# A change to a kernel

A Trainium2 kernel in raw Bass. Each change is traced through the code before it is run; then its result is given, and at the end why.

## The inputs

From the reference program:

~~~python
kernel_name = 'mk_decoder_preln_d2_seqx_r8_6d664f'
~~~

The reference program's inputs, by name, type and shape:

~~~text
x: float32 [2, 512, 128]
ctx_768: float32 [2, 77, 96]
L0_attn_cons_vec: float32 [16]
L0_attn_Wq: float32 [128, 128]
L0_attn_bq: float32 [128]
L0_attn_Wk: float32 [128, 128]
L0_attn_bk: float32 [128]
L0_attn_Wv: float32 [128, 128]
L0_attn_bv: float32 [128]
L0_attn_cg_W: float32 [128, 16]
L0_attn_cg_b: float32 [16]
L0_attn_am_W: float32 [16, 16]
L0_attn_am_b: float32 [16]
L0_attn_ca_Win: float32 [128, 384]
L0_attn_ca_bin: float32 [384]
L0_attn_ca_Wout: float32 [128, 128]
L0_attn_ca_bout: float32 [128]
L0_attn_mc_Win: float32 [128, 384]
L0_attn_mc_bin: float32 [384]
L0_attn_mc_Wout: float32 [128, 128]
L0_attn_mc_bout: float32 [128]
L0_attn_Wo: float32 [128, 128]
L0_attn_bo: float32 [128]
L0_xattn_Wq: float32 [128, 128]
L0_xattn_bq: float32 [128]
L0_xattn_Wk: float32 [96, 128]
L0_xattn_bk: float32 [128]
L0_xattn_Wv: float32 [96, 128]
L0_xattn_bv: float32 [128]
L0_xattn_Wo: float32 [128, 128]
L0_xattn_bo: float32 [128]
L0_ffn_centroids: float32 [8, 128]
L0_ffn_routing_bias: float32 [8]
L0_ffn_Wfc_r: float32 [8, 512, 128]
L0_ffn_Wproj_r: float32 [8, 128, 512]
L0_ffn_Wfc_sh: float32 [2, 512, 128]
L0_ffn_Wproj_sh: float32 [2, 128, 512]
L1_attn_qkv_w: float32 [384, 128]
L1_attn_qkv_b: float32 [384]
L1_attn_proj_w: float32 [128, 128]
L1_attn_proj_b: float32 [128]
L1_xattn_Wq: float32 [128, 128]
L1_xattn_bq: float32 [128]
L1_xattn_Wk: float32 [96, 128]
L1_xattn_bk: float32 [128]
L1_xattn_Wv: float32 [96, 128]
L1_xattn_bv: float32 [128]
L1_xattn_W1: float32 [128, 256]
L1_xattn_b1: float32 [256]
L1_xattn_W2: float32 [256, 128]
L1_xattn_b2: float32 [128]
L1_ffn_Wg: float32 [16, 128]
L1_ffn_W1: float32 [16, 128, 128]
L1_ffn_W2: float32 [16, 64, 128]
L1_ffn_Ws1: float32 [128, 256]
L1_ffn_Ws2: float32 [128, 128]
~~~

## The kernel

This version passes the check below. Parts that the changes do not touch are left out, as marked.

~~~python
from contextlib import ExitStack
import numpy as np
import concourse.bass as bass
from concourse import mybir
F32 = mybir.dt.float32
BF16 = mybir.dt.bfloat16
F32R = mybir.dt.float32r
ALU = mybir.AluOpType
ACT = mybir.ActivationFunctionType
AX = mybir.AxisListType
P = 128
D = 128
NB, S = 2, 512
# ... lines 14 to 23 left out
class Sems:
    def __init__(self, nc, ctx):
        self.nc, self.ctx, self.made = nc, ctx, {}
# ... lines 27 to 32 left out
class Chain:
    def __init__(self, eng, sem):
        self.eng, self.sem, self.n = eng, sem, 0
# ... lines 36 to 39 left out
class LayerNorm:
    def __init__(self, K, tag, banks=(0, 1)):
        self.K, self.tag, self.banks = K, tag, banks
        self.stats_done = K.sem(f"{tag}_stats_done")
        self.aggr_done = K.sem(f"{tag}_aggr_done")
        self.std_ready = K.sem(f"{tag}_std_ready")
        self.rstd_ready = K.sem(f"{tag}_rstd_ready")
        self.xn_ready = K.sem(f"{tag}_xn_ready")
        self.turned = K.sem(f"{tag}_turned")
        self.h_ready = K.sem(f"{tag}_h_ready")
        self.h_by_dve = K.sem(f"{tag}_h_by_dve")
    def table(self, act):
        K, nc = self.K, self.K.nc
        nc.scalar.activation(K.warm[:, :], K.eps[:, :], ACT.Sqrt)
    def stats(self, dve, b):
        K, nc = self.K, self.K.nc
# ... lines 56 to 61 left out
        K, nc = self.K, self.K.nc
# ... lines 63 to 70 left out
        K, nc = self.K, self.K.nc
# ... lines 72 to 78 left out
        K, nc = self.K, self.K.nc
# ... lines 80 to 83 left out
    def evacuate(self, act, b, bank=None):
        K, nc = self.K, self.K.nc
        bank = self.banks[b] if bank is None else bank
# ... lines 87 to 92 left out
    def turn(self, pe, b, bank=None):
        K, nc = self.K, self.K.nc
        bank = self.banks[b] if bank is None else bank
# ... lines 96 to 107 left out
class Job:
    stride = None
    def __init__(self, q, k, v, rows, heads, hd, b, key_tiles, q0, k0, out, scale, width, mparts, after=()):
        self.q, self.k, self.v, self.rows = q, k, v, rows
        self.heads, self.hd, self.b, self.key_tiles, self.q0, self.k0 = heads, hd, b, key_tiles, q0, k0
        self.out, self.scale, self.width, self.mparts = out, scale, width, mparts
        self.after = after
        self.after_v = self.after_b = ()
        self.G = len(heads)
        self.keys = sum(n for _, n in key_tiles)
        self.stride = self.stride or self.keys
        if self.keys > 512 // self.G:
            self.a_blocks = [([qt], [[j], [j + 1]]) for j in range(0, self.G, 2) for qt in range(TPB)]
        else:
            self.a_blocks = [([qt, qt + 1], [list(range(self.G))] * 2) for qt in range(0, TPB, 2)]
        self.units = [(kt, j) for kt in range(len(key_tiles)) for j in range(self.G)]
# ... lines 124 to 129 left out
    def max_rows(self, part):
        row, h0 = self.rows + part, self.heads[0]
        return self.by_tile(self.q[row:row + 1, h0:h0 + self.G, :].rearrange("r h t -> r (h t)"))
# ... lines 133 to 137 left out
class PairJob(Job):
    SIDE, STEP, PARTS = 64, 8, 6
    def columns(self, heads, tile, mx):
        pair = heads[0][0] // 2
        return mx[:, tile, pair:self.G:self.G // 2]
# ... lines 143 to 148 left out
    def max_rows(self, part):
        pair = self.heads[0] // 2
        return self.by_tile(self.q[self.PARTS + self.STEP * part::self.SIDE, pair:pair + self.G // 2, :]
                            .rearrange("r h t -> r (h t)"))
class CrossJob(Job):
# ... lines 154 to 161 left out
    def products(self, heads, q0):
        g = self.heads[0] // 4
        return [(0, self.G * CTX_PAD, self.q[:, g, q0:q0 + P], self.k[:, g, :, self.k0:self.k0 + CTX_PAD])]
class StripJob(Job):
    def __init__(self, q, k, v, strip, b, out, scale, mparts, first=0, count=4):
        super().__init__(q, k, v, 32, list(range(4 * strip + first, 4 * strip + first + count)), 8, b, KEY_TILES, b * S,
                         b * S, out, scale, 32, mparts)
        self.strip, self.first = strip, first
# ... lines 170 to 175 left out
    def max_rows(self, part):
        row = 32 * self.first + 8 * (3 - self.strip) + part
        return self.by_tile(self.q[row:row + 32 * (self.G - 1) + 1:32, self.strip, self.q0:self.q0 + S])
class Attention:
# ... lines 180 to 184 left out
    A_BANK, B_BANK, O_BANK = 0, 4, 7
    def __init__(self, K, tag, jobs, lead, lead_blocks, probs, osb, negmax, prologue=(), extras=None, held=(), evacuate_on_vector=False,
                 busy=(0, 0, 7), within=0):
        self.evacuate_on_vector, self.within = evacuate_on_vector, within
        self.K, self.jobs, self.lead, self.lead_blocks = K, jobs, lead, lead_blocks
# ... lines 190 to 203 left out
        for u, job in enumerate(jobs):
            self.landed_at.append(32 + (self.landed_at[u - lead - 1] if u > lead else 0))
# ... lines 206 to 208 left out
        for u, job in enumerate(jobs):
# ... lines 210 to 212 left out
            for i, (kt, j) in enumerate(job.units):
                self.unit_at[u, i] = g
                g += 1
                if j == job.G - 1:
                    self.group_end.append((g - 1, u, kt))
# ... lines 218 to 220 left out
        extras = extras or {}
        self.order = list(prologue)
        self._schedule(extras, held)
        self.order = [x for step in self.order for x in (step, *extras.get(("after", step), []))]
        self._keep_busy(*busy)
        self.free_at, self.count, self.bank_of, uses = {}, {}, {}, []
        for step in self.order:
            read = self.read_when(step)
            if read:
# ... lines 230 to 232 left out
                uses.append(read)
# ... lines 234 to 239 left out
        return self.counted(self.misc_read) if step[0] in "MT" else None
    def _schedule(self, extras, held):
        order, jobs = self.order, self.jobs
        todo, late = list(self.group_end), []
        g = 0
        def flush(upto, jobs_to=len(jobs)):
            for at, step in [x for x in late if x[0] <= upto]:
                order.append(step)
                late.remove((at, step))
            while todo and todo[0][0] <= upto - self.V_LAG and todo[0][1] < jobs_to:
                _, u, kt = todo.pop(0)
                order.append(("V", u, kt))
                if kt == len(jobs[u].key_tiles) - 1:
                    order.append(("E", u, 0))
                    late.append((upto + self.T_LAG, ("T", u, 0)))
        starts = [0, *held, len(jobs)]
        for first, end in zip(starts, starts[1:]):
# ... lines 257 to 265 left out
            for n, (u, i) in enumerate(units):
# ... lines 267 to 269 left out
                while issued < wanted:
                    v, at = blocks[issued]
                    order.append(("A", v, at))
# ... lines 273 to 281 left out
                if u in whole:
                    order.append(("M", u, 0))
                    whole = []
                order.append(("B", u, i))
# ... lines 286 to 292 left out
    def _keep_busy(self, first, each, bank):
        order, count, ramp = [], first, first > 0
        for step in self.order:
            ramp = (ramp or step[0] == "K") and step[0] != "V"
            if step[0] == "A" and ramp:
                order += [("K", count, bank)] if count else []
                count = each
            order.append(step)
        self.order = order
    def mx(self, u):
        G = self.jobs[u].G
        return self.max_columns(u).rearrange("p (j t) -> p t j", j=G)
    def max_columns(self, u):
        return self.negmax[:, u % (self.lead + 1), 0:TPB * self.jobs[u].G]
    def slot_free(self, pe, step):
        before = self.free_at[step][0]
# ... lines 309 to 312 left out
    def extra_tensor(self, pe, step):
        pass
# ... lines 315 to 320 left out
    def tensor(self, pe):
        K, nc, ps = self.K, self.K.nc, self.K.ps
        for step in self.order:
            kind, u, i = step
            if kind == "K":
                keep_busy(K, i, u)
                continue
            if kind not in "AMBVET":
                self.extra_tensor(pe, step)
                continue
            job = self.jobs[u]
            if kind == "A":
                tiles, heads = job.a_blocks[i]
                n = self.a_at[u, i]
                if i == 0:
                    for s, value in job.after:
                        pe.wait_ge(s, value)
                self.slot_free(pe, step)
                keep_busy(K, self.bank_of[step], self.within)
# ... lines 340 to 346 left out
            elif kind == "M":
                pe.wait_ge(self.a_max_done, self.a_at[u, len(job.a_blocks) - 1] + 1)
                self.slot_free(pe, step)
                nc.tensor.transpose(ps[0:TPB * job.G, self.bank_of[step], 0:P], self.max_columns(u), K.ident[:, :]) \
# ... lines 351 to 365 left out
            elif kind == "V":
# ... lines 367 to 374 left out
                for j in range(job.G):
                    slot = g[j] % self.P_SLOTS
                    last = nc.tensor.matmul(
                        ps[job.width * j:job.width * (j + 1), self.O_BANK, :],
# ... lines 379 to 381 left out
            elif kind == "T":
                pe.wait_ge(self.o_evacuated, u + 1)
                self.slot_free(pe, step)
                rows = job.G * job.width
# ... lines 386 to 389 left out
    def vector(self, dve):
        nc, ps = self.K.nc, self.K.ps
        turned = 0
        for step in self.order:
# ... lines 394 to 398 left out
            if kind == "A":
# ... lines 400 to 408 left out
                else:
                    scores = scores.rearrange("p b (j k) -> p b j k", k=job.stride)[:, :, :, 0:job.keys]
                    maxima = self.mx(u)[:, tiles[0]:tiles[1] + 1, 0:job.G]
# ... lines 412 to 414 left out
            elif kind == "M":
                dve.wait_ge(self.m_first_part, u + 1)
                part = job.mparts[0:TPB * job.G, u % (self.lead + 1), :, :]
                first = part[:, 0, :] if part.dtype == BF16 else as_f32(part[:, 0, :])
                nc.vector.tensor_tensor(part[:, 1, :], ps[0:TPB * job.G, self.bank_of[step], 0:P], first, ALU.subtract) \
                    .then_inc(self.misc_read, 1)
            elif kind == "E" and self.evacuate_on_vector:
# ... lines 422 to 424 left out
                rows = job.G * job.width
                nc.vector.tensor_copy(self.osb[0:rows, u % 2, :], ps[0:rows, self.O_BANK, :])                     .then_inc(self.o_evacuated, 1)
            elif kind == "T":
# ... lines 428 to 430 left out
                hd, G, w = job.hd, job.G, job.width
                tile = ps[:, self.bank_of[step], 0:TPB * G * w].rearrange("p (t j w) -> p t j w", t=TPB, w=w)
                inv = self.K.inv[:, 0:TPB * G].rearrange("p (t j) -> p t j", t=TPB)
# ... lines 434 to 438 left out
                out = job.out[:, t0:t0 + TPB, h0 * hd:(h0 + G) * hd].rearrange("p t (j d) -> p t j d", d=hd)
                nc.vector.tensor_tensor(out, tile[:, :, :, 0:hd], inv.unsqueeze(3).broadcast_to([P, TPB, G, hd]),
                                        ALU.mult).then_inc(self.misc_read, 1)
    def scalar(self, act):
        nc, ps = self.K.nc, self.K.ps
        for step in self.order:
# ... lines 445 to 457 left out
                nc.scalar.activation(self.probs[0:size, g % self.P_SLOTS, :],
                                     ps[0:size, self.B_BANK + g % self.B_SLOTS, :],
                                     ACT.Exp, scale=scale).then_inc(self.probs_ready, 1)
            elif kind == "M":
                slot = u % (self.lead + 1)
                act.wait_ge(self.m_turned, u + 1)
                if u > self.lead:
                    act.wait_ge(self.m_landed[slot], self.landed_at[u - self.lead - 1])
                nc.scalar.copy(job.mparts[0:TPB * job.G, slot, 0, :], ps[0:TPB * job.G, self.bank_of[step], 0:P]) \
                    .then_inc(self.m_first_part, 1)
            elif kind == "E" and not self.evacuate_on_vector:
                act.wait_ge(self.pv_done, self.pv_at[u, len(job.key_tiles) - 1] + 1)
                if u >= 2:
                    act.wait_ge(self.o_turned, u - 1)
                rows = job.G * job.width
                nc.scalar.copy(self.osb[0:rows, u % 2, :], ps[0:rows, self.O_BANK, :]).then_inc(self.o_evacuated, 1)
    def sync(self, sp):
        for step in self.order:
            kind, u, i = step
            if kind not in "AMBVET":
                self.extra_sync(sp, step)
                continue
            if kind != "M":
                continue
            job = self.jobs[u]
            slot = u % (self.lead + 1)
            sp.wait_ge(self.misc_read, self.m_count(u))
            for part in range(2):
                dst, src = job.max_rows(part), job.mparts[0:TPB * job.G, slot, part, :]
                if src.dtype == F32R:
                    dst, src = as_f32(dst), as_f32(src)
                sp.dma_start(dst, src).then_inc(self.m_landed[slot], 16)
class Stacks:
    def __init__(self, K, tag, items, slots, bufs, bank):
        self.K, self.items, self.slots, self.bank = K, items, slots, bank
        self.full, self.rest, self.parts = bufs
        self.projected = K.sem(f"{tag}_projected")
        self.gate_done = K.sem(f"{tag}_gate_done")
        self.f_by_act = K.sem(f"{tag}_f_by_act")
        self.f_by_dve = K.sem(f"{tag}_f_by_dve")
        self.part1_done = K.sem(f"{tag}_part1_done")
        self.rest_done = K.sem(f"{tag}_rest_done")
        self.part2_done = K.sem(f"{tag}_part2_done")
        self.part3_done = K.sem(f"{tag}_part3_done")
        self.v_done = K.sem(f"{tag}_v_done")
        self.cut = [n for n, it in enumerate(items) if it["kind"] in "qk"]
        self.stacked = [K.sem(f"{tag}_stacked{i}") for i in range(len(self.cut))]
    def number(self, n, test):
        return sum(bool(test(it)) for it in self.items[:n + 1])
    def _m(self, n):
        return self.cut.index(n)
    def read_when(self, n):
        it = self.items[n]
        if it["kind"] == "v":
            return self.v_done, self.number(n, lambda x: x["kind"] == "v")
        if it["kind"] == "gate":
            return self.gate_done, self.number(n, lambda x: x["kind"] == "gate")
        if it.get("gated"):
            return self.f_by_dve, self.number(n, lambda x: x.get("gated"))
        return self.part1_done, self._m(n) + 1
    def stacked_when(self, n):
        parts = self.items[n]["parts"]
        return self.stacked[self._m(n)], 16 * parts * (parts + 1) // 2
    def v_when(self, n):
# ... lines 522 to 533 left out
        K, nc, it = self.K, self.K.nc, self.items[n]
        bank = self.bank(n)
# ... lines 536 to 544 left out
        K, nc, it = self.K, self.K.nc, self.items[n]
# ... lines 546 to 572 left out
        K, nc, it = self.K, self.K.nc, self.items[n]
        bank = self.bank(n)
# ... lines 575 to 620 left out
    def loads(self, n):
# ... lines 622 to 628 left out
        for size in range(count, 0, -1):
            for part in range(size):
                at = row + hd * (part if it["kind"] == "q" else size - 1 - part)
                places.append((part, it["stack"][at:at + hd, :, it["s0"]:it["s0"] + it["cols"]]))
# ... lines 633 to 666 left out
class Region:
    SIZE = 49152
    def __init__(self, sb):
        self.sb, self.users = sb, 0
# ... lines 671 to 685 left out
def attention_buffers(sb, tag, where):
    return (sb("probs_" + tag, [P, Attention.P_SLOTS, 512], F32, where), sb("osb_" + tag, [P, 2, 512], F32, where),
            sb("negmax_" + tag, [P, 5, TPB * 4], F32, where))
# ... lines 689 to 692 left out
def keep_busy(K, bank, count):
    for _ in range(count):
        K.nc.tensor.matmul(K.ps[:, bank, 3 * P:4 * P], K.squares[:, 0, :], K.squares[:, 1, :], start=True, stop=True,
                           skip_group_check=True)
def turn_tiles(nc, pe, K, src, bank0, ready, sem, first=0, count=NT):
# ... lines 698 to 712 left out
def decoder_kernel(nc, A, out):
    ctx = ExitStack()
    with ctx:
        K = Kernel()
        K.nc = nc
        K.sem = Sems(nc, ctx)
        def sb(name, shape, dt=F32, where=ctx):
            return where.enter_context(nc.sbuf_tensor(name, shape, dt))
        K.ps = ctx.enter_context(nc.psum_tensor("ps", [P, 8, 512], F32))
        K.x_tok = sb("x_tok", [P, NT, D])
        K.h_ft = sb("h_ft", [P, NB * S])
        K.xn = sb("xn", [P, NT, D])
        K.stats = sb("stats", [P, NT, 6])
        K.mv = sb("mv", [P, NT, 2])
        K.std = sb("std", [P, 2, NT])
        K.eps = sb("eps", [P, 1])
        K.warm = sb("warm", [P, 1])
        K.ident = sb("ident", [P, P])
        K.inv = sb("inv", [P, 64])
        K.by_strip = sb("columns_by_strip", [P, len(COLUMNS)])
        K.gate = sb("gate", [P, HALF])
# ... lines 734 to 742 left out
        K.squares = squares_sb
# ... lines 744 to 790 left out
        Q = QuantTiles(K, sb)
        X = CrossTiles(K, sb, W, row, y_ft)
        with ExitStack() as st:
            experts_gelu(K, sb, st, W, A, routing_b, wfc, wproj, h2, ffn0_loaded, nc, Q, X, weights, columns_sb, wide, ft_a, col, row,
                         (w1, w2, ws1, ws2, xw1, xw2), rest_loaded, first_sems)
        experts_sems = sorted(set(K.sem.made) - set(keep))
        with ExitStack() as st:
            outputs = quantised_attention(K, sb, st, row, Q, tok_a, ft_a, nc, quant_tiles, experts_sems)
        hid, up2, h2_last = silu_tiles
        tail = HeadsTail(K, sb, col, row, tok_a, ft_a, xw1, xw2, cross_tiles[0], h2_last, up2, (w1, ws1), rest_loaded,
                         W["L1_ffn_Wg"])
        ready = SiluConstants(K, sb)
        with ExitStack() as st:
            cross_attention_heads(K, sb, st, W, X, tok_a, nc, cross_tiles[1:], tail, ready, outputs)
        with ExitStack() as st:
            experts_silu(K, sb, st, W, w2, ws2, out, nc, Q, hid, tail, ready)
CAUSAL_W = 0.7
META_W = (0.9 - 0.8) / 0.2 * 0.3
class GatedAttention(Attention):
    lead_growth = 4
    FILL_BANK = 6
    def __init__(self, K, stk, stk_prologue, bufs, jobs, lead, prologue, extras, held, W, col, row, wide):
        self.wide = wide
        self.own_bank = {wide.TURN: 4, wide.Q: 5, wide.SCORES: 7}
        self.stk, self.stk_prologue, self.W, self.col, self.row = stk, stk_prologue, W, col, row
        self.tok_a, self.tok_b, self.ft_a, self.c_ft = bufs[3:]
        self.mix_read_act = K.sem("mix_read_act")
        self.mix_read_dve = K.sem("mix_read_dve")
        self.mix_ready = K.sem("mix_ready")
        self.mix_step = K.sem("mix_step")
# ... lines 821 to 827 stand in the diff
        for s in self.mixes:
            steps += (s[0], s[2]) in (("C", 1), ("D", 1))
            self.step_at[s] = steps
    def read_when(self, step):
        kind, u, i = step
        if kind == "P" and u >= self.stk_prologue:
            return self.stk.read_when(u)
        if kind in "CD":
            return self.counted(self.mix_read_act if i == 0 else self.mix_read_dve)
        if kind == "X":
            return None if i in self.own_bank else self.wide.freed(u, i)
        return super().read_when(step)
    def read(self, step):
        return self.free_at[step][1]
    def last_turned(self, eng, b, meta):
        u = max(n for n, j in enumerate(self.jobs) if j.b == b and j.meta == meta)
        eng.wait_ge(*self.free_at["T", u, 0][1])
    def extra_tensor(self, pe, step):
        K, nc, ps, bank = self.K, self.K.nc, self.K.ps, self.bank_of.get(step)
        kind, b, i = step
        if kind == "P":
            if b >= self.stk_prologue:
                self.slot_free(pe, step)
            if b == self.stk_prologue:
                pe.wait_ge(*self.late_loaded)
            if b == 7:
                self.ln.wait_half(pe, 1)
            if self.stk.items[b].get("meta") is not None:
                pe.wait_ge(self.c_ready, self.stk.items[b]["meta"] + 1)
            self.stk.pe_project(pe, b)
            if b == self.stk_prologue - 1:
                self.ln.turn(pe, 1)
        if kind == "W":
            pe.wait_ge(*self.read(("D", b, 0)))
            nc.tensor.matmul(ps[:, self.FILL_BANK, :], self.W["L0_attn_mc_Wout"][:, :],
                             self.ft_a[:, b * S:(b + 1) * S], start=True, stop=True).then_inc(self.wide.n["meta_done"], 1)
        if kind == "X":
            if bank is not None:
                self.slot_free(pe, step)
            self.wide.tensor(pe, b, i, self.own_bank.get(i, bank))
        if kind not in "CD":
            return
        half = slice(b * S, (b + 1) * S)
        self.slot_free(pe, step)
        if i == 0 or (kind, i) == ("C", 2):
            self.last_turned(pe, b, kind == "D")
            src = self.tok_b if i == 0 else self.tok_a
            for t in range(TPB):
                last = nc.tensor.transpose(ps[:, bank, t * P:(t + 1) * P], src[:, b * TPB + t, :], K.ident[:, :])
        elif i == 1:
            pe.wait_ge(*self.read((kind, b, 0)))
            w = self.W["L0_attn_ca_Wout" if kind == "C" else "L0_attn_mc_Wout"]
            last = nc.tensor.matmul(ps[:, bank, :], w[:, :], self.ft_a[:, half], start=True, stop=True)
        else:
            pe.wait_ge(self.c_ready, NB + b + 1)
            for t in range(TPB):
                last = nc.tensor.matmul(ps[:, bank, t * P:(t + 1) * P],
                                        self.ft_a[:, b * S + t * P:b * S + (t + 1) * P],
                                        self.W["L0_attn_Wo"][:, :], start=True, stop=True, skip_group_check=True)
        last.then_inc(self.mix_ready, 1)
    def extra_scalar(self, act, step):
        kind, b, i = step
        if kind == "P":
            self.stk.act_first(act, b)
        elif kind == "Q":
# ... lines 893 to 906 left out
        elif kind in "CD" and i == 0:
# ... lines 908 to 913 left out
        K, nc = self.K, self.K.nc
        kind, b, i = step
# ... lines 916 to 921 left out
        if kind not in "CD" or i == 0:
# ... lines 923 to 952 left out
        K, nc, stk = self.K, self.K.nc, self.stk
# ... lines 954 to 966 left out
        kind, n, _ = step
# ... lines 968 to 972 left out
def gated_attention(K, sb, st, A, W, col, row, packed, tok_a, ft_a, w_ident, x_loaded, w_loaded, gated_tiles, wide, wfc, wproj,
# ... lines 974 to 989 left out
    def q_or_k(kind, w, b, stack, hd, parts, h=None, **more):
        weights, bias = W["L0_attn_" + w][:, :], "L0_attn_" + w.replace("W", "b")
        items.append(dict(kind=kind, w=weights, sides=PAIR_SIDES if parts == 3 else 1,
                          bias=(col_at if parts == 3 else col)[bias], h=h or K.h_ft, t0=b * S, cols=S, s0=0,
                          stack=stack[:, b, :, :], hd=hd, parts=parts, **more))
    def v_of(w, b, v, hd, h=None, **more):
        items.append(dict(kind="v", w=W["L0_attn_" + w][:, :], bias=row["L0_attn_" + w.replace("W", "b")],
# ... lines 997 to 999 left out
    for b in range(NB):
        q_or_k("k", "Wk", b, k16, 8, 3, step=8, filled=(made_k, 1))
        items.append(dict(kind="gate", w=W["L0_attn_cg_W"][:, :], bias=gate_bias[:, :], h=K.h_ft, t0=b * S,
# ... lines 1003 to 1012 left out
    PROLOGUE, PROLOGUE_CUTS = 4, 2
    stk = Stacks(K, "stk0", items, 2, stack_buffers(sb, "0", 2, st),
                 lambda n: 2 + n if n < PROLOGUE else att.bank_of["P", n, 0])
    def jobs_of(kind, b, first):
# ... lines 1017 to 1021 left out
        for g, count in groups:
# ... lines 1023 to 1030 left out
            out.append(job)
        return out
    jobs = []
# ... lines 1034 to 1038 left out
    def item_steps(first, n, at, extras, gap=2):
        for i in range(n):
            extras.setdefault(2 * (at + gap * i), []).append(("P", first + i, 0))
            extras.setdefault(2 * (at + gap * i + 1), []).append(("Q", first + i, 0))
            extras.setdefault(2 * (at + gap * i + 2), []).append(("R", first + i, 0))
    extras = {}
    item_steps(4, 3, 1, extras)
    item_steps(7, 4, 12, extras)
    item_steps(11, 3, 40, extras)
    for i in range(3):
        extras.setdefault(2 * (46 + i), []).append(("C", 0, i))
    item_steps(14, 3, 50, extras)
    for at, step in ((168, ("C", 1, 0)), (170, ("C", 1, 1)), (172, ("C", 1, 2)), (174, ("P", 17, 0)),
                     (175, ("P", 18, 0))):
        extras.setdefault(at, []).append(step)
    held = 15
    extras["held", held] = [("Q", 17, 0), ("Q", 18, 0), ("R", 17, 0), ("R", 18, 0), ("P", 19, 0)] + [("D", 0, 0), ("D", 0, 1), ("D", 0, 2), ("K", 8, 7)]
    extras["end"] = [("D", 1, 0)]
    prologue = [("P", n, 0) for n in range(PROLOGUE)]
    last_gated = max(u for u, j in enumerate(jobs) if j.out is tok_a)
    extras["after", ("E", last_gated, 0)] = [("F", last_gated, 0), ("F", last_gated, 1)]
    X = WideCross
    extras.setdefault(100, []).append(("X", 0, X.KV))
    extras["held", held] += [("X", 0, X.NORM)]
    extras["after", ("A", held, 1)] = [("X", 0, X.TURN)]
    extras["after", ("A", held, 3)] = [("X", 0, X.Q)]
    extras["after", ("A", held + 1, 1)] = [("X", 0, X.SCORES)]
    extras["after", ("M", held + 1, 0)] = [("K", 4, 3)]
    for at, step in ((178, X.PROBS), (182, X.VALUES), (186, X.OUT), (191, X.STATS2)):
        extras.setdefault(at, []).append(("X", 0, step))
    extras["after", ("E", len(jobs) - 1, 0)] = [("X", 0, X.TURN2)]
    extras["after", ("T", len(jobs) - 1, 0)] = [("X", 0, X.LOW), ("X", 0, X.RAW)]
# ... lines 1071 to 1076 stand in the diff
        tile, name = ((wfc, "L0_ffn_Wfc"), (wproj, "L0_ffn_Wproj"))[i]
        act.dma_start(tile[:, :, :], A[name]).then_inc(ffn0_loaded, 16)
    att.load_experts = load_experts
    att.experts_loaded = ffn0_loaded
    ln = LayerNorm(K, "ln0")
    x_second = K.sem("x_second")
    gate_ready, gate_sum = K.sem("gate_ready"), K.sem("gate_sum")
    late_loaded = K.sem("late_loaded")
    att.ln = ln
    jobs[0].after = [*jobs[0].after, (ln.h_by_dve, 1)]
    att.cleared = (made_v, 5)
    att.late_loaded = (late_loaded, 16 * (len(packed) - 3))
    FIRST_BUSY = 22
    squares = packed[0][0]
    x_tiles = A["x"].rearrange("b (t p) d -> p (b t) d", p=P)
    def whole(tile):
        return tile[:, :] if len(tile.shape) == 2 else tile[:, :, :]
    with nc.Block() as block:
        @block.sync
        def _(sp):
            sp.dma_start(K.x_tok[:, 0:TPB, :], x_tiles[:, 0:TPB, :]).then_inc(x_loaded, 16)
            sp.dma_start(squares[:, 0:FIRST_SQUARES, :], A["squares"][:, 0:FIRST_SQUARES, :]).then_inc(w_loaded, 16)
            for tile, name in packed[1:4]:
                src = A[name] if tile.shape[0] == A[name].shape[0] else A[name].broadcast_to(list(tile.shape))
                sp.dma_start(whole(tile), src).then_inc(w_loaded, 16)
            sp.dma_start(squares[:, FIRST_SQUARES:, :], A["squares"][:, FIRST_SQUARES:, :]).then_inc(late_loaded, 16)
            for tile, name in packed[4:]:
                src = A[name] if tile.shape[0] == A[name].shape[0] else A[name].broadcast_to(list(tile.shape))
                sp.dma_start(whole(tile), src).then_inc(late_loaded, 16)
            att.sync(sp)
        @block.scalar
        def _(act):
# ... lines 1109 to 1116 left out
            att.scalar(act)
# ... lines 1118 to 1135 left out
        def _(pe):
            pe.wait_ge(w_ident, 3)
            for _ in range(FIRST_BUSY):
                nc.tensor.matmul(K.ps[:, att.FILL_BANK, 3 * P:4 * P], K.ident[:, :], K.ident[:, :], start=True, stop=True,
# ... lines 1140 to 1147 left out
            keep_busy(K, att.FILL_BANK, 4)
            ln.wait_half(pe, 0)
            att.tensor(pe)
        @block.vector
        def _(dve):
# ... lines 1153 to 1164 left out
            att.vector(dve)
def attention_block(nc, att):
    with nc.Block() as block:
        @block.sync
        def _(sp):
            att.sync(sp)
        @block.scalar
        def _(act):
            att.scalar(act)
        @block.tensor
        def _(pe):
            att.tensor(pe)
        @block.vector
        def _(dve):
            att.vector(dve)
# ... lines 1180 to 1190 left out
class WideCross:
# ... lines 1192 to 1194 left out
    def __init__(self, K, sb, W, col, row, y_ft, tok_a, ft_a, h2, wfc, routing_b):
        self.wfc, self.routing_b = wfc, routing_b
        self.first = sb("first_expert", [P, 2, 512], F32R)
        self.raw, self.biased = sb("raw", [P, NT, self.EXPERTS]), sb("biased", [P, NT, self.EXPERTS])
        self.K, self.W, self.col, self.row, self.y_ft = K, W, col, row, y_ft
        self.tok_a, self.ft_a, self.h2 = tok_a, ft_a, h2
        self.k = sb("k_all", [P, NB * CTX_LEN])
        self.v = sb("v_all", [CTX_LEN, NB, D])
        self.red = sb("red_all", [P, 3, NT])
        self.ln, self.ln2 = LayerNorm(K, "ln1"), LayerNorm(K, "ln2")
        self.n = {x: K.sem("x0_" + x) for x in (
            "kv_done", "k_out", "v_out", "q_done", "q_out", "s_done", "max_done", "shifted", "exp_done", "sum_done",
            "inverted", "normed", "turned", "p_out", "o_done", "o_out", "bias_added", "y_done", "added", "h_high",
            "h_low", "residual", "raw_done", "raw_out", "biased", "w_high", "w_low", "meta_done")}
# ... lines 1209 to 1221 left out
        K, nc, n, W = self.K, self.K.nc, self.n, self.W
# ... lines 1223 to 1273 left out
        K, nc, n = self.K, self.K.nc, self.n
# ... lines 1275 to 1304 left out
        K, nc, n, red = self.K, self.K.nc, self.n, self.red
# ... lines 1306 to 1390 left out
class QuantTiles:
    BANK = (2, 4, 6)
    def __init__(self, K, sb):
        self.v = sb("v_q", [P, NB, TPB, 16, 32])
        self.wT = sb("wqT", [P, 4, D])
        self.bias = sb("qkv_bias", [1, 3, D])
        self.ones_row = sb("ones_row", [1, 512])
        self.ones = sb("ones_rows", [6, P])
        self.round = sb("plus_round", [P, 1])
        self.ends = sb("x_ends", [P, 2, NB])
        self.strip = sb("strip_rows", [P, 2, 4, 4])
        self.picked = sb("strip_picked", [P, 2, 4])
        self.bounds = sb("strip_bounds", [P, 2, 2, 4])
        self.ident = sb("ident_bf16", [P, P], BF16)
# ... lines 1405 to 1441 left out
class CrossTiles:
    def __init__(self, K, sb, W, row, y_ft):
        keys = NB * CTX_LEN
        self.K, self.W, self.row, self.y_ft = K, W, row, y_ft
        self.q = sb("qs_x", [P, 4, NB * S], F32R)
        self.k = sb("ks_x", [P, 4, 4, NB * CTX_PAD], F32R)
        self.v = sb("v_x", [P, NB, 1, 16, 32])
        self.full = sb("full_kx", [P, keys])
        self.parts = sb("parts_kx", [P, 2, keys], F32R)
        self.n = {x: K.sem("kx_" + x) for x in ("made", "projected", "full", "first", "second", "v_out", "stacked")}
# ... lines 1452 to 1464 left out
        K, nc, keys = self.K, self.K.nc, NB * CTX_LEN
# ... lines 1466 to 1472 left out
        K, nc = self.K, self.K.nc
# ... lines 1474 to 1483 left out
        K, nc = self.K, self.K.nc
# ... lines 1485 to 1798 left out
class Ranges:
    NEG_MIN, MAX, SCALE, INV, LOW, HIGH = range(6)
    def __init__(self, nc, tile, w):
        self.nc, self.tile, self.w = nc, tile, w
# ... lines 1803 to 1805 left out
        chain(self.nc.vector.tensor_reduce(self.column(self.NEG_MIN, a), src, AX.X, ALU.min, negate=True))
# ... lines 1807 to 1818 left out
        t, vec = self.tile, self.nc.vector
        neg_min, top, scale, inv, zero, high = (t[:, i, :] for i in range(6))
        chain(vec.tensor_tensor(scale, top, neg_min, ALU.add))
        chain(vec.tensor_scalar(scale, scale, 1.0 / QMAX, 1e-8, ALU.mult, ALU.max))
        chain(vec.reciprocal(inv, scale))
        chain(vec.tensor_tensor(zero, neg_min, inv, ALU.mult))
        chain(vec.tensor_scalar(zero, zero, ROUND, None, ALU.add))
        return vec.tensor_scalar(high, zero, -1.0, ROUND + QMAX, ALU.mult, ALU.add)
    def scaled(self, ops, dst, src, a=0):
        return ops.tensor_scalar(dst, src, self.column(self.INV, a), ROUND, ALU.mult, ALU.add)
    def ints(self, ops, dst, src, a=0):
        return ops.tensor_scalar(dst, src, ROUND, self.column(self.HIGH, a), ALU.subtract, ALU.min)
    def rounded(self, chain, dst, src, a=0):
        chain(self.nc.vector.tensor_scalar(dst, src, self.column(self.INV, a), ROUND, ALU.mult, ALU.add))
        return self.nc.vector.tensor_scalar(dst, dst, self.column(self.LOW, a), self.column(self.HIGH, a), ALU.max,
                                            ALU.min)
    def value(self, dst, src, a=0):
        return self.nc.vector.tensor_scalar(dst, src, ROUND, self.column(self.SCALE, a), ALU.subtract, ALU.mult)
class WeightQuant:
    COUNT, STEPS = 4, 12
    def __init__(self, K, sb, qkv_w, proj_w):
        self.K = K
        self.out = sb("weights_quantised", [P, self.COUNT, D])
        self.ranges = [Ranges(K.nc, sb(f"weight_range{a}", [P, 6, 1]), 1) for a in range(self.COUNT)]
        self.src = [qkv_w[:, 0, :], qkv_w[:, 1, :], qkv_w[:, 2, :], proj_w[:, :]]
    def quantise(self, chain, a):
        r, dst = self.ranges[a], self.out[:, a, :]
        chain(r.reduce(chain, self.src[a]))
        r.follow(chain)
        chain(r.rounded(chain, dst, self.src[a]))
# ... lines 1849 to 1854 stand in the diff
        self.reduced = K.sem(f"{tag}_reduced")
        self.turned = K.sem(f"{tag}_turned")
        self.diagonal = K.sem(f"{tag}_diagonal")
        self.spread = K.sem(f"{tag}_spread")
    def tensor(self, pe, ends):
        K, nc, n = self.K, self.K.nc, self.n
        pe.wait_ge(self.reduced, 1)
        nc.tensor.transpose(K.ps[0:n, self.bank, 0:P], ends, K.ident[:, :]).then_inc(self.turned, 1)
        pe.wait_ge(self.diagonal, 1)
        nc.tensor.matmul(K.ps[:, self.bank, P:P + n], self.ones[0:n, :], self.tops[0:n, 1:1 + n], start=True,
                         stop=True, skip_group_check=True).then_inc(self.spread, 1)
    def vector(self, dve, chain):
        K, nc, n = self.K, self.K.nc, self.n
        dve.wait_ge(self.turned, 1)
        chain(nc.vector.tensor_reduce(self.tops[0:n, 0:1], K.ps[0:n, self.bank, 0:P], AX.X, ALU.max))
        nc.vector.tensor_scalar(self.tops[0:n, 1:1 + n], K.ident[0:n, 0:n], self.tops[0:n, 0:1], None, ALU.mult) \
            .then_inc(self.diagonal, 1)
        dve.wait_ge(self.spread, 1)
        return K.ps[:, self.bank, P:P + n]
class QuantOutputs:
    def __init__(self, K, row, Q, tok_a, ft_a, o_ints, out_range, spread_out, n, chain, tokens_done):
        self.K, self.row, self.Q, self.tok_a, self.ft_a, self.o_ints = K, row, Q, tok_a, ft_a, o_ints
        self.range, self.spread, self.n, self.chain, self.tokens_done = out_range, spread_out, n, chain, tokens_done
    def spread_range(self, pe):
        self.spread.tensor(pe, self.range.tile[:, 0:2, :].rearrange("p e a -> p (e a)"))
    def turn(self, pe, b):
        K, n = self.K, self.n
        pe.wait_ge(n["o_ints"], b + 1)
        for i in range(TPB):
            K.nc.tensor.matmul(K.ps[:, 4 + b, P * i:P * (i + 1)], self.o_ints[:, b * TPB + i, :], self.Q.ident[:, :],
                               start=True, stop=True, skip_group_check=True).then_inc(n["o_turned"], 1)
    def project(self, pe, b):
        K, n = self.K, self.n
# ... lines 1888 to 1899 left out
        K, nc, n, chain = self.K, self.K.nc, self.n, self.chain
# ... lines 1901 to 1917 left out
        K, n = self.K, self.n
# ... lines 1919 to 1921 left out
        K.nc.vector.scalar_tensor_tensor(out=tiles, in0=K.ps[:, 2 + b, :].rearrange("p (t d) -> p t d", d=D),
                                         scalar=self.range.column(Ranges.SCALE), in1=tiles, op0=ALU.mult,
                                         op1=ALU.add).then_inc(n["added"], 1)
        dve.wait_ge(n["added"], b + 1)
def quantised_attention(K, sb, st, row, Q, tok_a, ft_a, nc, tiles_of_region, done_sems):
    T = NB * S
    q, k, t, ints, x_scaled, xq, w_high, w_low, w_v, o_ints = tiles_of_region
    out_range = Ranges(nc, sb("out_range", [P, 6, 1], F32), 1)
    tops = sb("tops", [6, 7], F32)
    x_range = Ranges(nc, sb("x_range", [P, 6, 1], F32, st), 1)
    qkv_range = Ranges(nc, sb("qkv_range", [P, 6, 3], F32, st), 3)
    score_scale = sb("score_scale", [P, 1], F32, st)
    half_ends = sb("half_ends", [P, 2, 3, NB], F32, st)
    mparts = sb("mparts_q", [TPB * 4, 3, 2, P], BF16, st)
    n = {x: K.sem("q1_" + x) for x in ("x_scale", "x_quant", "w_high", "w_low", "w_v", "q_done", "k_done", "v_done",
                                       "reduced", "ranges", "q_scaled", "k_scaled", "v_scaled", "k_first", "q_ints0", "k_ints0", "q_ints1", "k_ints1",
                                       "v_ints", "v_ready", "first_strip", "strips", "score_scale", "o_scaled",
                                       "o_ints", "o_turned", "o_out0", "o_out1", "bias_added", "y_done", "added")}
    spread_qkv = Spread(K, "q1_qkv", 0, 3, tops, Q.ones)
    spread_out = Spread(K, "q1_out", 0, 1, tops, Q.ones)
    BANK = Q.BANK
    def half(b):
        return slice(b * S, (b + 1) * S)
    jobs = []
    for b in range(NB):
        for g in range(4):
            for first, count in [(0, 2), (2, 2)] if g == b == 0 else [(0, 4)]:
                jobs.append(StripJob(q, k, Q.v, g, b, tok_a, score_scale, mparts, first, count))
    jobs[0].after = [(n["first_strip"], 2), (n["q_scaled"], 2)]
    for u in range(2, len(jobs)):
        jobs[u].after = [(n["strips"], 2 * (u - 1))]
# ... lines 1953 to 1960 stand in the diff
    K.sem.release(done_sems)
    def strip_of(ops, which, g, b):
        return ops.tensor_scalar((q, k)[which][:, g, half(b)], ints[:, which, half(b)], Q.low(which, g),
                                 Q.high(which, g), ALU.max, ALU.min)
    def ends_by_half(dve, a, done):
        for b in range(NB):
            dve.wait_ge(done, b + 1)
            product = K.ps[:, BANK[a] + b, :]
            chain(nc.vector.tensor_reduce(half_ends[:, 0, a, b:b + 1], product, AX.X, ALU.min, negate=True))
            chain(nc.vector.tensor_reduce(half_ends[:, 1, a, b:b + 1], product, AX.X, ALU.max))
    with nc.Block() as block:
        @block.tensor
        def _(pe):
            Q.bias_of_values(K, 1)
            pe.wait_ge(n["w_high"], 1)
            for a in range(2):
                for b in range(NB):
                    pe.wait_ge(n["x_quant"], b + 1)
                    nc.tensor.matmul(K.ps[:, BANK[a] + b, :], w_high[:, a, :], xq[:, half(b)], start=False, stop=False,
                                     skip_group_check=True)
                    pe.wait_ge(n["w_low"], 1)
                    nc.tensor.matmul(K.ps[:, BANK[a] + b, :], w_low[:, a, :], xq[:, half(b)], start=False, stop=True,
                                     skip_group_check=True).then_inc((n["q_done"], n["k_done"])[a], 1)
            pe.wait_ge(n["w_v"], 1)
            for b in range(NB):
                for i in range(TPB):
                    tokens = slice(b * S + i * P, b * S + (i + 1) * P)
                    last = nc.tensor.matmul(K.ps[:, BANK[2] + b, i * P:(i + 1) * P], as_f32(xq[:, tokens]), w_v[:, :],
                                            start=False, stop=True, skip_group_check=True)
                last.then_inc(n["v_done"], 1)
            spread_qkv.tensor(pe, qkv_range.tile[:, 0:2, :].rearrange("p e a -> p (e a)"))
            att.tensor(pe)
        @block.scalar
        def _(act):
# ... lines 1995 to 1999 left out
            for a, b in ((0, 0), (0, 1), (1, 1), (2, 0), (2, 1)):
                nc.scalar.activation(t[:, a, half(b)], K.ps[:, BANK[a] + b, :], ACT.Identity, bias=Q.round[:, :],
                                     scale=qkv_range.column(Ranges.INV, a)) \
                    .then_inc((n["q_scaled"], n["k_scaled"], n["v_scaled"])[a], 1)
            nc.scalar.activation(K.warm[:, :], K.eps[:, :], ACT.Exp)
            act.wait_ge(n["score_scale"], 1)
            att.scalar(act)
        @block.vector
        def _(dve):
# ... lines 2009 to 2043 left out
            att.vector(dve)
        @block.gpsimd
        def _(pool):
            def values(b):
                pool.wait_ge(n["v_scaled"], b + 1)
# ... lines 2049 to 2071 left out
        def _(sp):
            att.sync(sp)
    return outputs
class HeadsTail:
    TURN, UP_A, UP_B, DOWN, STATS, TURN_H, LOW, RAW = range(8)
    EXPERTS, SPLITS = 16, 9
    def __init__(self, K, sb, col, row, tok_a, ft_a, xw1, xw2, relu, h2, up2, raw_up, rest_loaded, centroids):
        self.centroids = centroids
        self.prob, self.red = sb("prob1", [P, NT, self.EXPERTS]), sb("red1", [P, 3, NT])
        self.K, self.col, self.row, self.tok_a, self.ft_a = K, col, row, tok_a, ft_a
        self.xw1, self.xw2, self.relu, self.h2, self.up2, self.raw_up = xw1, xw2, relu, h2, up2, raw_up
        self.rest_loaded = rest_loaded
        self.ln = LayerNorm(K, "ln5")
        self.n = {x: K.sem("x2_" + x) for x in ("o_turned", "o_out", "up_done", "up_out", "bias_added", "y_done",
                                                "added", "h_high", "h_low", "w_high", "w_low", "raw_done",
                                                "max_done", "shifted", "exp_done")}
# ... lines 2088 to 2104 left out
        K, nc, n = self.K, self.K.nc, self.n
# ... lines 2106 to 2136 left out
        K, nc, n = self.K, self.K.nc, self.n
# ... lines 2138 to 2156 left out
        K, nc, n = self.K, self.K.nc, self.n
# ... lines 2158 to 2186 left out
class HeadsAttention(Attention):
    def __init__(self, tail, *given, **named):
        self.tail = tail
        super().__init__(*given, **named)
    def read_when(self, step):
        kind, b, i = step
        return self.tail.freed(b, i) if kind == "Y" else super().read_when(step)
    def extra_tensor(self, pe, step):
        kind, b, i = step
        if kind == "Y":
            if i == self.tail.TURN:
                last_job = max(u for u, job in enumerate(self.jobs) if job.b == b)
                pe.wait_ge(*self.free_at["T", last_job, 0][1])
            if step in self.bank_of:
                self.slot_free(pe, step)
            self.tail.tensor(pe, b, i, self.bank_of.get(step))
    def extra_scalar(self, act, step):
        kind, b, i = step
# ... lines 2205 to 2211 left out
        kind, b, i = step
# ... lines 2213 to 2216 left out
def cross_attention_heads(K, sb, st, W, X, tok_a, nc, tiles_of_region, tail, ready, outputs):
# ... lines 2218 to 2223 left out
    jobs = [CrossJob(X.q, X.k, X.v, 32, list(range(g, g + 4)), 8, b, [(0, NK)], b * S, b * CTX_PAD, tok_a, 8.0 ** -0.5,
                     32, mparts) for b in range(NB) for g in (0, 4, 8, 12)]
    for b in range(NB):
        jobs[4 * b].after = [(s["stacked"][b], 48)]
    extras = {at: [("Y", 0, step)] for at, step in ((24, tail.TURN), (25, tail.UP_A), (26, tail.UP_B), (28, tail.DOWN))}
    for k in range(tail.SPLITS):
        extras.setdefault(5 + 2 * k, []).append(("W", k, 0))
    extras["after", ("E", len(jobs) - 2, 0)] = [("Y", 0, tail.STATS)]
    extras["after", ("E", len(jobs) - 1, 0)] = [("Y", 0, tail.TURN_H)]
    extras["end"] = [("Y", 0, tail.RAW), ("Y", 0, tail.LOW), ("K", 8, 7)]
    att = HeadsAttention(tail, K, "attx", jobs, 4, 6, *attention_buffers(sb, "x", st), extras=extras, busy=(3, 2, 7))
# ... lines 2235 to 2247 left out
    with nc.Block() as block:
        @block.sync
        def _(sp):
            load(sp, 0, (0, 2))
            load(sp, 1, (0, 1, 2))
            att.sync(sp)
        @block.tensor
        def _(pe):
            outputs.spread_range(pe)
            keep_busy(K, 6, 6)
            for b in range(NB):
                outputs.turn(pe, b)
            keep_busy(K, 6, 1)
            for b in range(NB):
                outputs.project(pe, b)
            keep_busy(K, 6, 6)
# ... lines 2264 to 2268 left out
            att.tensor(pe)
        @block.scalar
        def _(act):
# ... lines 2272 to 2284 left out
            att.scalar(act)
# ... lines 2286 to 2289 left out
        def _(dve):
# ... lines 2291 to 2302 left out
            att.vector(dve)
class SiluConstants:
    E, NP_, PARTS = 16, 8, 72
    def __init__(self, K, sb):
        self.K = K
        self.parts = sb("comb1_parts", [P, NT, self.PARTS], BF16)
        self.pick = sb("pick1", [self.PARTS, self.NP_, 2, 64], BF16)
        self.keys = sb("tmp1", [P, NT, self.E])
        self.made, self.padded = K.sem("f1_made"), K.sem("f1_padded")
        self.run, self.chain, self.number = top2(K.nc, K.nc.vector, K, lambda *a: sb(*a[:-1]), None, "f1", self.E, self.keys[:, :, :])
# ... lines 2313 to 2505 left out
    A = {"x": I["x"], "ctx_768": np.transpose(I["ctx_768"], (2, 0, 1)).reshape(CTX_D, NB * CTX_LEN)}
# ... lines 2507 to 2583 left out
~~~

## The check

Each version is built for the chip and then run in the instruction-level simulator with its race detector on. The run must end, and the outputs must be finite and agree with the reference within bounds. A version can fail by a data race, a semaphore race, a deadlock, NaN or inf, wrong values, a read of memory that it has not written, or a refusal by the build. The simulator fills memory that was never written with NaN and refuses most reads of bytes that still belong to an earlier tile.

## Change 1, to the kernel above

~~~diff
--- before.py
+++ after.py
@@ -821,7 +821,7 @@
         self.c_ready = K.sem("c_ready")
         self.bias_added = K.sem("bias_added")
         super().__init__(K, "att0", jobs, lead, 8, *bufs[:3], prologue=prologue, extras=extras, held=held,
-                         busy=(0, 1, self.FILL_BANK))
+                         busy=(0, 2, self.O_BANK))
         self.mixes = [s for s in self.order if s[0] in "CD"]
         self.mix_at = {s: n + 1 for n, s in enumerate(self.mixes)}
         steps, self.step_at = 0, {}
@@ -1071,6 +1071,7 @@
     extras["end"] += [("K", 4, 7), ("W", 1, 0), ("K", 6, 7), ("X", 0, X.FIRST)]
     prologue[2:2] = [("Q", 0, 0)]
     prologue += [("Q", 2, 0), ("L", 0, 0), ("L", 2, 0)]
+    prologue.append(("K", 20, GatedAttention.FILL_BANK))
     bufs = (*attention_buffers(sb, "0", st), tok_a, tok_b, ft_a, c_ft)
     att = GatedAttention(K, stk, PROLOGUE, bufs, jobs, 2, prologue, extras, (held,), W, col, row, wide)
     def load_experts(act, i):
@@ -1849,6 +1850,13 @@
         chain(r.value(dst, dst))
 class QuantAttention(Attention):
     lead_growth = 4
+    def __init__(self, values_read, *given, **named):
+        self.values_read = values_read
+        super().__init__(*given, **named)
+    def extra_tensor(self, pe, step):
+        if step[0] == "G":
+            pe.wait_ge(*self.values_read)
+            keep_busy(self.K, self.O_BANK, step[1])
 class Spread:
     def __init__(self, K, tag, bank, w, tops, ones):
         self.K, self.bank, self.n, self.tops, self.ones = K, bank, 2 * w, tops, ones
@@ -1953,8 +1961,11 @@
     jobs[0].after_b = [(n["k_first"], 1), (n["k_scaled"], 1), (n["v_scaled"], 2)]
     for b in range(NB):
         jobs[5 * b].after_v = [(n["v_ready"], b + 1)]
-    att = QuantAttention(K, "attq", jobs, 2, 8, *attention_buffers(sb, "q", st), evacuate_on_vector=True,
-                         extras={g: [("K", 1, 1)] for g in range(105, 128, 2)}, busy=(0, 0, 1))
+    ramp = [("A", 0, 2), ("A", 0, 3)] + [("A", 1, i) for i in range(4)] + [("A", 2, i) for i in range(3)]
+    extras = {("after", step): [("G", 2, 0)] for step in ramp}
+    att = QuantAttention((n["v_scaled"], 2), K, "attq", jobs, 2, 8, *attention_buffers(sb, "q", st), evacuate_on_vector=True,
+                         extras={**extras, **{g: [("K", 1, 1)] for g in range(105, 128, 2)}},
+                         busy=(10, 0, 1))
     chain = Chain(nc.vector, K.sem("q1_chain"))
     outputs = QuantOutputs(K, row, Q, tok_a, ft_a, o_ints, out_range, spread_out, n, chain,
                            att.free_at["T", len(jobs) - 1, 0][1])
~~~

### Trace

1. The hunks, in order.
- Hunk 1, `GatedAttention.__init__`: `busy` goes from `(0, 1, FILL_BANK)` to `(0, 2, O_BANK)`; filler matmuls move from bank 6 to bank 7.
- Hunk 2, `gated_attention`: the prologue gains `("K", 20, 6)`.
- Hunk 3, `QuantAttention`: a constructor taking `values_read`, and a "G" step that waits and then fills `O_BANK` = 7.
- Hunk 4, `quantised_attention`: nine `("G", 2, 0)` steps after A steps, waiting on `(v_scaled, 2)`; `busy` goes from `(0, 0, 1)` to `(10, 0, 1)`.

2. What a filler writes. `keep_busy` issues `matmul(K.ps[:, bank, 3 * P:4 * P], K.squares[:, 0, :], K.squares[:, 1, :], start=True, stop=True)`: 128 partitions, columns 384 to 511, no wait, no increment. The operands are SBUF in, PSUM out, 128 columns, which is legal. The Trainium skill, page "PSUM — Partial Sum Buffer", says two engines on one bank and quadrant at once collide even on disjoint columns, and that a first matmul clears the written-bits of the whole bank. It also says matmuls complete in program order. So each filler must be ordered against every ScalarE and VectorE access of its bank.

3. Hunks 1 and 2 through `_keep_busy(0, 2, 7)`. At the start `count` = 0 and `ramp` = False. Before the change no "K" step preceded the first "V". With the prologue's "K", `ramp` turns True. The first A step adds nothing (`count` 0) and sets `count` = 2. Every later A step until the first "V" is preceded by `("K", 2, 7)`. Do they meet accumulation or evacuation in bank 7? The first "V" ends the ramp, and all these fillers are earlier matmuls on TensorE. The "E" reader waits `act.wait_ge(self.pv_done, ...)`, which follows them. The prologue projections use `2 + n`, banks 2 to 5. Bank 7 has no other user in that stretch.

4. The 20 fillers in bank 6. Bank 6 already receives `keep_busy(K, att.FILL_BANK, 4)` before `att.tensor(pe)`. With `B_BANK, O_BANK` = 4, 7 the B slots can reach bank 6, but every B matmul is issued after the prologue, and its `Exp` reader depends on it. `K.squares` is already read by the four earlier fillers, so no first read moves earlier. This closes by TensorE order.

5. The second ramp, at the held point. `extras["held", held]` holds `("K", 8, 7)` and then `("X", 0, X.NORM)`. That K turns `ramp` on again with `count` = 2. Each A step of jobs 15 and 16 is then preceded by `("K", 2, 7)` until the next "V". Before the change these were `("K", 1, 6)`. Who uses bank 7 in this window? `self.own_bank = {wide.TURN: 4, wide.Q: 5, wide.SCORES: 7}`, and `extras["after", ("A", held + 1, 1)] = [("X", 0, X.SCORES)]`. The "after" steps are spliced in before `_keep_busy` runs, so the order becomes `("A",16,1)`, `("X",0,SCORES)`, `("K",2,7)`, next A.

6. Is the ramp still on at SCORES, and does an A follow? `starts = [0, 15, len(jobs)]` begins a new segment at job 15. A "V" of job 15 needs its B steps, which need "M" of job 15 and `V_LAG` further units. The lead blocks are issued ahead through `while issued < wanted`. For keys > 512 // G, `a_blocks` has `TPB` = 4 blocks per head pair, so `("A",16,2)` and `("A",16,3)` follow `("A",16,1)`. The lines fixing `wanted` are left out. The printed placement supports an early position: TURN, Q and SCORES borrow banks 4, 5 and 7, the B and O banks, which are free only before the segment's first B and V. The filler after `("M",16,0)` is `("K", 4, 3)`, kept off bank 7. So `("K",2,7)` lands right behind SCORES.

7. What orders that filler against the readers of the scores? `self.wide.tensor(pe, b, i, self.own_bank.get(i, bank))` writes the scores into bank 7. The semaphores `s_done`, `max_done`, `shifted`, `exp_done` describe a softmax chain that starts from those scores; its bodies are left out. Scores in PSUM can only be taken out by VectorE or ScalarE. In `tensor`, `kind == "K"` runs `keep_busy(K, i, u)` and `continue`, before any `slot_free`. `read_when` returns `None if i in self.own_bank`, so no release is recorded either. TensorE order puts the filler after the SCORES matmuls, but nothing puts it before or after the reader released by them. The filler writes all four quadrants of bank 7 while the reader is free to start. The pair is unordered on every schedule. If the scores reach columns 384 to 511 they are also overwritten.

8. Hunk 4, the ten first fillers. `_keep_busy(10, 0, 1)` starts with `ramp` True and puts `("K", 10, 1)` before the first A; `count` is then 0. TensorE has just run `spread_qkv.tensor`, which uses bank 0. The projections use `BANK[a] + b`: banks 2 to 7. The fillers come before the `job.after` waits, but bank 1 has no printed reader in this block before the A steps, and readers of earlier blocks end with their block. Bank 1 is clear.

9. The G steps. Bank 7 holds values half 1 (`BANK[2] + 1`). ScalarE reads it at `(a, b)` = (2, 1) and increments `v_scaled` to 2, the value G waits for. VectorE's `ends_by_half` reads it earlier; those reductions feed `qkv_range`, and `spread_qkv.tensor` waits `reduced` before `att.tensor`. Both readers are thus ordered. Can the wait deadlock? `v_scaled` comes from activations issued before `att.scalar(act)`, which need no attention step. `jobs[0].after_b` already waits on the same value 2.

10. G against the output accumulation. Do all nine G steps precede the first "V"? Jobs 0 and 1 have G = 2, keys 512 > 256, hence 4 blocks each. The first eight blocks are A(0,0) to A(1,3), matching `lead_blocks` 8. With `lead_growth` 4, A(2,0) to A(2,2) follow early; job 0's first group ends at unit 1 plus `V_LAG`. `V_LAG` is left out, so the place of A(2,2) against `("V",0,0)` stays open. A G after it would clear the group's bits and give wrong values, later in the program than step 7. "G" is not in "AMBVET", so it takes the extra paths; `read_when` gives None for kinds outside "MT" in the printed line.

11. Weighing. Steps 3, 4, 8 and 9 close. Step 10 is only possible and lies in a later block. Step 7 is met first: the unguarded fillers in bank 7 behind `X.SCORES`, against the engine reading the scores. It rests on the ramp still being on at A(16,2), which the printed placement supports. The expected first failure is a PSUM bank conflict reported as a data race.

Verdict before the run: it fails with a data race (chance of passing: 22 in 100).

### Result

The version failed with a data race.

~~~text
PsumBankConflict: PSUM bank conflict (core 0): DVE READ(ps) and the earlier PE WRITE(ps) both use PSUM bank 7, partitions 0-31, and nothing orders them: the earlier instruction is PE instruction #809 and engine DVE is only synchronized with PE instructions through #803.
Prior Instruction I-2359 :  PE Matmult out=[dt.float32@ps_set+3968:[[4096, 128], [1, 128]]] in=[dt.float32@square_weights_set+128:[[2048, 128], [1, 128]], dt.float32@square_weights_set:[[2048, 128], [1, 128]]] start_tensor_calc=True stop_tensor_calc=True tile_size=(128, 128) tile_position=(0, 0) 
Current Instruction I-2938 : DVE TensorReduce wait:S[x0_s_done]>=1 out=[dt.float32@red_all_set:[[24, 128], [1, 4]]] in=[dt.float32@ps_set+3584:[[4096, 128], [77, 4], [1, 77]]] op=AluOpType.max axis=AxisListType.X  update:S[x0_max_done]++1
~~~

## Trying a fix

Step 7 found this: PE Matmult #809 at ps+3968 is bank 7, column 384; DVE TensorReduce reads ps+3584 and waits only for `x0_s_done`, synchronized through #803. A repair can keep the second ramp's fillers off `SCORES`' bank while the first ramp keeps bank 7.

~~~diff
--- before.py
+++ after.py
@@ -295,4 +295,6 @@
         for step in self.order:
             ramp = (ramp or step[0] == "K") and step[0] != "V"
+            if step[0] == "X":
+                bank = self.FILL_BANK
             if step[0] == "A" and ramp:
                 order += [("K", count, bank)] if count else []
~~~

Only `GatedAttention` orders hold X steps. `KV` at unit 100 and `NORM` precede the held ramp's A steps, so its fillers return to bank 6, where single fillers passed at those places; two add no new reader pairing. The first ramp keeps bank 7 and the doubled count. The main risk is the later block: a G step after job 0's first V would clear bank 7's written-bits, and `V_LAG` is left out. That keeps the chance moderate. Chance of passing: 77 in 100.

The patched version passed the check.

The run confirms that moving the restarted ramp's fillers off the borrowed bank removes the conflict; the patched version was not run on a chip. It cures the fault without adding order, and gives up only bank 7 for the fillers that `_keep_busy` places after the first X step. The doubled count, the first ramp's bank 7 and the G steps stay. The forecast's "`KV` at unit 100 and `NORM` precede the held ramp's A steps" rests on left-out lines of `_schedule`. Its "where single fillers passed at those places" is false for the first A step of the held ramp: in the passing kernel `count` was still 0 there and no filler was placed, while the patched version places two in bank 6. That those two are safe is shown by the passing run, not by the earlier kernel.

## Why change 1 failed

The deciding rule is in the Trainium skill, "PSUM — Partial Sum Buffer": two engines must be ordered per bank and quadrant, not per address.

In the passing kernel the ramp fillers went to bank 6, away from the scores. The eight held fillers in bank 7 precede the scores matmuls, so the reader's wait covers them by matmul order. A run on the chip would be harmed if the two overlap in time: that page reports `PSUM_COLLISION`, status 1004, and wrong reads even on disjoint columns (not run here).

The trace in hindsight. Step 7 decided it, on the order built in steps 5 and 6. Step 5 slips once: "Before the change these were `("K", 1, 6)`"; the first ramped A got no filler, as `count` was still 0.

The message settles step 7's doubts: the reader is VectorE's max reduction over 4 × 77 = 308 columns, 0 to 307, so the scores it reads are not overwritten. It also bears out step 6, which inferred the live ramp without the `wanted` lines. Step 7 inferred the reader from semaphore names, and step 8 assumed that earlier blocks' readers had finished. The patched version keeps step 10's G steps and shows no wrong values in the simulator.

To carry over. When the bank of unsynchronised filler matmuls changes, list every place the schedule generator emits them, including ramps restarted later. Check each against every access of that bank by another engine, in steps that borrow the bank too, by bank and quadrant rather than by column.
